# Coarse and fine geometric tables: partition-aligned weighting on Pool, with the swapped halves filled in by ScalarE

A Trainium2 kernel in raw Bass, reviewed for correctness before it was run.

## The reference

~~~python
import numpy as np
import jax
import jax.numpy as jnp
def _softmax(x, axis=-1):
    return jax.nn.softmax(x, axis=axis)
def _gelu(x):
    return jax.nn.gelu(x, approximate=True)
def _silu(x):
    return jax.nn.silu(x)
def _sigmoid(x):
    return jax.nn.sigmoid(x)
def _layernorm(x, axis=-1, eps=1e-05):
    m = jnp.mean(x, axis=axis, keepdims=True)
    v = jnp.var(x, axis=axis, keepdims=True)
    return (x - m) / jnp.sqrt(v + eps)
def _scatter_add(tgt, idx, src, axis=0):
    return tgt.at[idx].add(src)
def _segment_sum(src, seg, n):
    return jax.ops.segment_sum(src, seg, n)
kernel_name = 'mk_adaln_ffn_d1_seqx_r4_da1406'
def setup_inputs(seed: int=0):
    np.random.seed(seed)
    _w = jnp.asarray
    def _rec_inputs():
        import jax
        import jax.numpy as jnp
        _rk = jax.random.key(seed)
        x = -0.0003929 + 0.9999 * jax.random.normal(jax.random.fold_in(_rk, 1), (128, 64, 1024), jnp.float32)
        _lenS = 64 - jax.random.randint(jax.random.fold_in(_rk, 7), (128,), 0, max(1, 64 // 4) + 1, jnp.int32)
        _lenS2 = 64 - jax.random.randint(jax.random.fold_in(_rk, 8), (128,), 0, max(1, 64 // 4) + 1, jnp.int32)
        itok_B_8_3872 = jax.random.randint(jax.random.fold_in(_rk, 11), (128,), 8, 3873, jnp.int32)
        return (x, itok_B_8_3872)
    x, itok_B_8_3872 = _rec_inputs()
    def _L0_cond_setup():
        import math
        import jax, jax.numpy as jnp
        import numpy as np
        H, N, B, L = (64, 64, 16, 1024)
        DT_MIN, DT_MAX = (0.001, 0.1)
        def _get_kernel(log_dt, C, log_A_real, A_imag, length):
            Cc = C[..., 0] + 1j * C[..., 1]
            dt = jnp.exp(log_dt)
            A = -jnp.exp(log_A_real) + 1j * A_imag
            dtA = A * dt[:, None]
            P = dtA[:, :, None] * jnp.arange(length, dtype=jnp.float32)
            Cs = Cc * (jnp.exp(dtA) - 1.0) / A
            K = 2.0 * jnp.einsum('hn,hnl->hl', Cs, jnp.exp(P)).real
            return K
        key = jax.random.key(seed)
        ks = jax.random.split(key, 6)
        u = jax.random.normal(ks[0], (B, H, L), dtype=jnp.float32)
        length = jax.random.randint(ks[1], (B,), 0, L)
        log_dt = jax.random.uniform(ks[2], (H,), dtype=jnp.float32) * (math.log(DT_MAX) - math.log(DT_MIN)) + math.log(DT_MIN)
        C = jax.random.normal(ks[3], (H, N, 2), dtype=jnp.float32)
        log_A_real = jnp.log(0.5 * jnp.ones((H, N), dtype=jnp.float32))
        A_imag = math.pi * jnp.broadcast_to(jnp.arange(N, dtype=jnp.float32), (H, N))
        D = jax.random.normal(ks[4], (H,), dtype=jnp.float32)
        return {'u': u, 'length': length, 'log_dt': log_dt, 'C': C, 'log_A_real': log_A_real, 'A_imag': A_imag, 'D': D}
    _L0_cond_all = _L0_cond_setup()
    _L0_cond_in = {k: v for k, v in _L0_cond_all.items() if k in ('log_dt', 'C', 'log_A_real', 'A_imag', 'D')}
    del _L0_cond_all
    def _L0_ffn_setup():
        import jax, jax.numpy as jnp
        import numpy as np
        R = 16
        LORA_ALPHA = 16
        SCALING = LORA_ALPHA / R
        key = jax.random.key(seed)
        kx, kr, ka = jax.random.split(key, 3)
        B, S, D, DO, E = (4, 512, 1024, 1024, 8)
        x = jax.random.normal(kx, (B, S, D), dtype=jnp.float32)
        bound_r = 1.0 / np.sqrt(D)
        route_w = jax.random.uniform(kr, (E, D), jnp.float32, -bound_r, bound_r)
        bound_a = 1.0 / np.sqrt(D)
        A = jax.random.uniform(ka, (E, R, D), jnp.float32, -bound_a, bound_a)
        kb = jax.random.fold_in(key, 7)
        Bw = jax.random.normal(kb, (E, DO, R), dtype=jnp.float32) * 0.02
        return {'x': x, 'route_w': route_w, 'A': A, 'Bw': Bw}
    _L0_ffn_all = _L0_ffn_setup()
    _L0_ffn_in = {k: v for k, v in _L0_ffn_all.items() if k in ('route_w', 'A', 'Bw')}
    del _L0_ffn_all
    return {'x': x, 'itok_B_8_3872': itok_B_8_3872, 'L0_cond_log_dt': _L0_cond_in['log_dt'], 'L0_cond_C': _L0_cond_in['C'], 'L0_cond_log_A_real': _L0_cond_in['log_A_real'], 'L0_cond_A_imag': _L0_cond_in['A_imag'], 'L0_cond_D': _L0_cond_in['D'], 'L0_ffn_route_w': _L0_ffn_in['route_w'], 'L0_ffn_A': _L0_ffn_in['A'], 'L0_ffn_Bw': _L0_ffn_in['Bw']}
def reference(x, itok_B_8_3872, L0_cond_log_dt, L0_cond_C, L0_cond_log_A_real, L0_cond_A_imag, L0_cond_D, L0_ffn_route_w, L0_ffn_A, L0_ffn_Bw):
    import jax
    import jax.numpy as jnp
    def _L0_cond_ref(u, length, log_dt, C, log_A_real, A_imag, D):
        import math
        import jax, jax.numpy as jnp
        import numpy as np
        H, N, B, L = (64, 64, 16, 1024)
        DT_MIN, DT_MAX = (0.001, 0.1)
        def _get_kernel(log_dt, C, log_A_real, A_imag, length):
            Cc = C[..., 0] + 1j * C[..., 1]
            dt = jnp.exp(log_dt)
            A = -jnp.exp(log_A_real) + 1j * A_imag
            dtA = A * dt[:, None]
            P = dtA[:, :, None] * jnp.arange(length, dtype=jnp.float32)
            Cs = Cc * (jnp.exp(dtA) - 1.0) / A
            K = 2.0 * jnp.einsum('hn,hnl->hl', Cs, jnp.exp(P)).real
            return K
        Bq, Hq, Lq = u.shape
        mask = (jnp.arange(Lq) < length[:, None]).astype(u.dtype)
        u_m = u * mask[:, None, :]
        kernel = _get_kernel(log_dt, C, log_A_real, A_imag, Lq)
        n = 2 * Lq
        k_f = jnp.fft.rfft(kernel, n=n)
        u_f = jnp.fft.rfft(u_m, n=n)
        y = jnp.fft.irfft(u_f * k_f, n=n)[..., :Lq]
        y = y + u_m * D[:, None]
        return y * mask[:, None, :]
    def _L0_ffn_ref(x, route_w, A, Bw):
        import jax, jax.numpy as jnp
        import numpy as np
        R = 16
        LORA_ALPHA = 16
        SCALING = LORA_ALPHA / R
        logits = jnp.einsum('bsd,ed->bse', x, route_w)
        topk_v, topk_idx = jax.lax.top_k(logits, 1)
        E = logits.shape[-1]
        route_weight = jax.nn.one_hot(topk_idx[..., 0], E, dtype=logits.dtype) * topk_v
        h = jnp.einsum('bsd,erd->bser', x, A)
        wh = route_weight[..., None] * h
        out = jnp.einsum('bser,eor->bso', wh, Bw) * SCALING
        return out
    x = x + _L0_ffn_ref(_L0_cond_ref(x, itok_B_8_3872, L0_cond_log_dt, L0_cond_C, L0_cond_log_A_real, L0_cond_A_imag, L0_cond_D), L0_ffn_route_w, L0_ffn_A, L0_ffn_Bw)
    return x
_drawn_inputs = setup_inputs
def setup_inputs(seed=0):
    import zlib
    import numpy as np
    out = dict(_drawn_inputs(seed))
    spreads = {'L0_cond_log_A_real': (-0.6931471824645996, 0.2)}
    factors = {}
    for name, (base, spread) in spreads.items():
        noise = np.random.default_rng([zlib.crc32(name.encode()), seed]).standard_normal(out[name].shape)
        drawn = base * np.exp(spread * noise) if base else spread * noise
        out[name] = jnp.asarray(drawn.astype(out[name].dtype))
    for name, factor in factors.items():
        out[name] = (out[name] * factor).astype(out[name].dtype)
    return out
~~~

## The kernel before

This version failed with a data race:

~~~text
RaceCondition: Serialization hazard (Pool instruction with Q7 core 4 writing SBUF partitions 64-79 then Pool instruction with Q7 core 0 writing SBUF partitions 64-79): the earlier instruction is Pool instruction #34 and engine Pool is only synchronized with Pool instructions through #28 when the current instruction issues; two Q7 cores both reading, or both writing, the same 16 SBUF partitions at the same time can corrupt data and hang the Pool engine (seen on trn2 hardware). Make the Pool engine wait for the earlier instruction's completion before it issues the current one.
Earlier instruction:
I-701 :  PL TensorTensor wait:S[wave_done]>=1 out=[dt.float32@coarse_set:[[2048, 128], [1, 64]]] in=[dt.float32@wave_set:[[512, 128], [1, 64]], dt.float32@mag_set:[[2048, 128], [1, 64]]] op=AluOpType.mult  update:S[weighed]++1
Current instruction:
I-702 :  PL TensorTensor out=[dt.float32@coarse_set+132096:[[2048, 64], [1, 64]]] in=[dt.float32@wave_set:[[512, 64], [1, 64]], dt.float32@mag_set:[[2048, 64], [1, 64]]] op=AluOpType.mult  update:S[weighed]++1
~~~

Parts that the change does not touch are left out, as marked.

~~~python
import concourse.bass as bass
import numpy as np
from concourse import mybir
from contextlib import ExitStack
F32 = mybir.dt.float32
F32R = mybir.dt.float32r
I32 = mybir.dt.int32
ALU = mybir.AluOpType
ACT = mybir.ActivationFunctionType
AX = mybir.AxisListType
P = 128
ROUND = 12582912.0
TURN = 6.283185
def conv_ffn_kernel(nc, x, lens, log_dt, Cw, log_A_real, A_imag, D, route_w, Aw, Bw, out):
    B, H, L = x.shape
    N = A_imag.shape[1]
    E, R, _ = Aw.shape
    ER = E * R
    NB = L // P
    NE = NB // 2
    Q = 2 * P
    NS = NE - 1
    NW = ER + E
    HALF = L // 2
    G16 = 16
    assert B == P and 2 * N == P and ER == P and HALF == 512 and H % 8 == 0
    ctx = ExitStack()
    with ctx:
        def sb(name, shape, dt=F32):
            return ctx.enter_context(nc.sbuf_tensor(name, shape, dt))
        def bank(name):
            return ctx.enter_context(nc.psum_tensor(name, [P, 512], F32))
        def sem(name):
            return ctx.enter_context(nc.semaphore(name))
        ident = sb("ident", [P, P])
        twin = sb("twin", [P, P])
        grid16 = sb("grid16", [P, G16])
        desc = sb("desc", [P, E])
        quarter = sb("quarter", [P, 1])
        posn = sb("posn", [P, NB])
        lens_i = sb("lens_i", [P, P], I32)
        lens_f = sb("lens_f", [P, P])
        mask = sb("mask", [P, 2, NE, P])
        zeros = sb("zeros", [1, P])
        Dcol = sb("Dcol", [P, H])
        route_nat = sb("route_nat", [E, L])
        A_nat = sb("A_nat", [P, L])
        B_nat = sb("B_nat", [P, NB, ER])
        Wt = sb("Wt", [P, NB, NW])
        Bw_hi = sb("Bw_hi", [P, L], F32R)
        Bw_lo = sb("Bw_lo", [P, L], F32R)
        logs = sb("logs", [H, N + 1])
        A_im = sb("A_im", [H, N])
        C_nat = sb("C_nat", [H, N, 2])
        V, VH, VL, RHO = range(4)
        LR, M0, M1, BR, CK = range(5)
        pack1 = sb("pack1", [H, 4, 2, N])
        pack2 = sb("pack2", [H, 5, 2, N])
        tab1 = sb("tab1", [P, 4, H])
        tab2 = sb("tab2", [P, 5, H])
        FIRST = 4
        RHO_PARTS = [(0, FIRST), (FIRST, H // 2 - FIRST), (H // 2, H // 2)]
        COARSE, FINE = range(2)
        rho16 = sb("rho16", [P, H, G16])
        mag = sb("mag", [P, 2, H, G16])
        magN = sb("magN", [P, H, G16])
        coarse = sb("coarse", [P, 2, H, G16])
        fine = sb("fine", [P, 2, H, G16])
        ex = sb("ex", [H, 5, 2 * N])
        exps = sb("exps", [H, N + 1])
        w = sb("w", [H, N])
        w12 = sb("w12", [H, N], F32R)
        w2 = sb("w2", [H, N])
        v12 = sb("v12", [H, N], F32R)
        em1 = sb("em1", [H, N])
        sq = sb("sq", [H, 2, N])
        den = sb("den", [H, N])
        rden = sb("rden", [H, N])
        err = sb("err", [H, N])
        turns_of = sb("turns_of", [H, 2, N])
        Lm1 = sb("Lm1", [H, 2, N])
        Lre = sb("Lre", [H, N])
        prod = sb("prod", [H, 2, 2, N])
        cprod = sb("cprod", [H, 2, 2, N])
        Craw = sb("Craw", [H, 2, N])
        CA = sb("CA", [H, 2, N])
        warm = sb("warm", [P, 1])
        phase = sb("phase", [H, 2, N])
        rr = sb("rr", [H, 2 * N])
        er = sb("er", [H, 2 * N])
        sine = sb("sine", [H, 2, N])
        sine_half = sb("sine_half", [H, 2, N])
        cm1 = sb("cm1", [H, 2, N])
        xt = [sb(f"xt{s}", [P, L]) for s in range(4)]
        Xhi = [sb(f"Xhi{s}", [P, 2, HALF], F32R) for s in range(2)]
        Xlo = [sb(f"Xlo{s}", [P, 2, HALF], F32R) for s in range(2)]
        xeven = sb("xeven", [P, HALF])
        step_h = sb("step_h", [P, G16, G16])
        step_t = sb("step_t", [P, G16, G16])
        step_l = sb("step_l", [P, G16, G16])
        turns_h = sb("turns_h", [P, 2, G16, G16])
        turns_t = sb("turns_t", [P, 2, G16, G16])
        whole = sb("whole", [P, 2, G16, G16])
        frac1 = sb("frac1", [P, 2, G16, G16])
        frac2 = sb("frac2", [P, 2, G16, G16])
        fraction = sb("fraction", [P, 2, G16, G16])
        wave = sb("wave", [P, 2, G16, G16])
        both = sb("both", [P, 2, G16, G16])
        Grev = [sb(f"Grev{s}", [P, Q]) for s in range(2)]
        Ghi = [sb(f"Ghi{s}", [P, Q], F32R) for s in range(4)]
# ... lines 111 to 123 left out
        Y = sb("Y", [P, 2, NE, P])
        top = sb("top", [P, 1])
        rank = sb("rank", [P, E])
        best = sb("best", [P, 1])
# ... lines 128 to 132 left out
        kdram = nc.dram_tensor("kdram", [2, P + Q], F32, kind="Internal").ap()
# ... lines 134 to 140 left out
        def psK(h):
            return psX[h.n][0:2, 0:P] if h.n < 2 else psS[0:2, 384:384 + P]
        in_logs = sem("in_logs")
        in_par = sem("in_par")
# ... lines 145 to 157 left out
        pack2_done = sem("pack2_done")
        exps_set = sem("exps_set")
        den_set = sem("den_set")
        rden_set = sem("rden_set")
        ca_set = sem("ca_set")
        g_set = sem("g_set")
        tabs_turned = sem("tabs_turned")
        tab_done = sem("tab_done")
        rho_done = sem("rho_done")
        mag_done = sem("mag_done")
        mask_done = sem("mask_done")
        w_turned = sem("w_turned")
        w_done = sem("w_done")
        b_turned = sem("b_turned")
        bhi_set = sem("bhi_set")
        blo_set = sem("blo_set")
        x_in = [sem(f"x_in{s}") for s in range(4)]
        k_out = [sem(f"k_out{s}") for s in range(2)]
        t_in = [sem(f"t_in{s}") for s in range(2)]
        o_out = [sem(f"o_out{s}") for s in range(2)]
        steps_done = sem("steps_done")
        turns_done = sem("turns_done")
        whole_done = sem("whole_done")
        frac1_done = sem("frac1_done")
        frac2_done = sem("frac2_done")
        frac_done = sem("frac_done")
        wave_done = sem("wave_done")
        weighed = sem("weighed")
        both_done = sem("both_done")
        grev_done = sem("grev_done")
        ghi_done = sem("ghi_done")
        glo_done = sem("glo_done")
        mx_done = sem("mx_done")
        b_mm = sem("b_mm")
        kcol_done = sem("kcol_done")
        k_turned = sem("k_turned")
        krow_done = sem("krow_done")
        bhi_done = sem("bhi_done")
        blo_done = sem("blo_done")
        thi_done = sem("thi_done")
        tlo_done = sem("tlo_done")
        xt_done = sem("xt_done")
        xhi_done = sem("xhi_done")
        xeven_done = sem("xeven_done")
        xlo_even = sem("xlo_even")
        xlo_odd = sem("xlo_odd")
        s_mm = sem("s_mm")
        s0_copied = sem("s0_copied")
        brought_done = sem("brought_done")
        s_carried = sem("s_carried")
        shi_done = sem("shi_done")
        slo_done = sem("slo_done")
        y_mm = sem("y_mm")
        y_masked = sem("y_masked")
        z_mm = sem("z_mm")
        top_done = sem("top_done")
        rank_done = sem("rank_done")
# ... lines 215 to 223 left out
        class Head:
            def __init__(self, n):
                self.n = n
                self.half = n // 2
                self.quarter = n // 4
                self.s2 = n % 2
                self.s4 = n % 4
                self.there = 0 <= n < H
        class Part:
            def __init__(self, k, start, stop):
                self.k = k
                self.start = start
                self.n = stop - start
                self.heads = slice(start, stop)
        EDGES = [0, FIRST] + list(range(G16, H + 1, G16))
        parts = [Part(k, EDGES[k], EDGES[k + 1]) for k in range(len(EDGES) - 1)]
        def part_at(h):
            for part in parts[2:]:
                if part.start == h.n:
                    return part
# ... lines 244 to 246 left out
        def exponents(eng, start, n):
            heads = slice(start, start + n)
            eng.tensor_tensor(rho16[:, heads, :],
                              tab1[:, RHO, heads].rearrange("p (h a) -> p h a", a=1).to_broadcast([P, n, G16]),
                              grid16[:, :].rearrange("p (a g) -> p a g", a=1).to_broadcast([P, n, G16]),
                              ALU.mult).then_inc(rho_done, 1)
        def need(eng, s, count):
# ... lines 254 to 263 left out
        def _(sp):
# ... lines 265 to 272 left out
            def write_kernel(h):
                need(sp, krow_done, h.n + 1)
                need(sp, t_in[h.s2], h.half * 16)
                sp.dma_start(bass.AP(kdram.tensor, h.s2 * (P + Q), [[P, 2], [1, P]]),
                             krow[h.s2][:, :]).then_inc(k_out[h.s2], 16)
            def skew_kernel(h):
                need(sp, thi_done, h.n - 1)
                need(sp, tlo_done, h.n - 1)
                need(sp, k_out[h.s2], h.half * 16 + 16)
                sp.dma_start(Traw[h.s2][:, :],
                             bass.AP(kdram.tensor, h.s2 * (P + Q), [[1, P], [1, Q]])
                             ).then_inc(t_in[h.s2], 16)
            def store_half(h, j):
                need(sp, added, h.n * 2 + j + 1)
                half = slice(j * 512, (j + 1) * 512)
                sp.dma_start(bass.AP(out.tensor, h.n * L + j * 512, [[H * L, P], [1, 512]]),
                             ost[h.s2][:, half]).then_inc(o_out[h.s2], 16)
            def step(head):
                if head(2).there:
# ... lines 292 to 319 left out
        def _(pool):
# ... lines 321 to 323 left out
            pool.memset(twin[:, :], 0.0).then_inc(consts, 1)
            pool.iota(grid16[:, :], pattern=[[-1, G16]], base=G16 - 1, channel_multiplier=0,
                      allow_small_or_imprecise_dtypes=True).then_inc(consts, 1)
            pool.iota(desc[:, :], pattern=[[-1, E]], base=E, channel_multiplier=0,
# ... lines 328 to 347 left out
            pool.tensor_tensor(cprod[:, 1, :, :], C_parts, over(Ai), ALU.mult).then_inc(g_set, 1)
            pool.wait_ge(exps_set, 1)
            pool.tensor_tensor(sq[:, 0, :], ar, ar, ALU.mult).then_inc(g_set, 1)
            pool.wait_ge(g_set, 3)
            pool.tensor_tensor(den[:, :], sq[:, 0, :], sq[:, 1, :], ALU.add).then_inc(den_set, 1)
            pool.tensor_tensor(cprod[:, 0, :, :], C_parts, over(ar), ALU.mult).then_inc(g_set, 1)
            pool.wait_ge(g_set, 4)
            pool.tensor_tensor(Craw[:, 0, :], cprod[:, 0, 0, :], cprod[:, 1, 1, :], ALU.subtract).then_inc(g_set, 1)
            pool.tensor_tensor(Craw[:, 1, :], cprod[:, 0, 1, :], cprod[:, 1, 0, :], ALU.add).then_inc(g_set, 1)
            pool.wait_ge(g_set, 6)
            pool.wait_ge(tab_done, 1)
            def angle_steps(part):
                need(pool, turns_done, part.k * 4)
                need(pool, frac2_done, part.k * 2)
                for t, table in ((step_h, VH), (step_t, V), (step_l, VL)):
                    pool.tensor_tensor(t[:, 0:part.n, :],
                                       tab1[:, table, part.heads].rearrange("p (h a) -> p h a", a=1)
                                       .to_broadcast([P, part.n, G16]),
                                       grid16[:, :].rearrange("p (a g) -> p a g", a=1)
                                       .to_broadcast([P, part.n, G16]), ALU.mult).then_inc(steps_done, 1)
            def turn_parts(part):
                need(pool, whole_done, part.k + 1)
                need(pool, turns_done, part.k * 4 + 4)
                need(pool, frac2_done, part.k * 2)
                pool.tensor_tensor(frac1[:, :, 0:part.n, :], whole[:, :, 0:part.n, :],
                                   turns_h[:, :, 0:part.n, :], ALU.subtract).then_inc(frac1_done, 1)
            def weigh(part):
                need(pool, wave_done, part.k + 1)
                top, low = slice(0, N), slice(N, P)
                for dst, to, src, fr, by in (
                        (coarse[:, 0], slice(0, P), COARSE, slice(0, P), mag[:, COARSE]),
                        (coarse[:, 1], low, COARSE, top, mag[:, COARSE]),
                        (coarse[:, 1], top, COARSE, low, magN[:, :, :]),
                        (fine[:, 0], top, FINE, top, mag[:, FINE]),
                        (fine[:, 0], low, FINE, top, mag[:, FINE]),
                        (fine[:, 1], top, FINE, low, mag[:, FINE]),
                        (fine[:, 1], low, FINE, low, mag[:, FINE])):
                    pool.tensor_tensor(dst[to, part.heads, :], wave[fr, src, 0:part.n, :],
                                       by[fr, part.heads, :], ALU.mult).then_inc(weighed, 1)
            def g_table(h):
                need(pool, weighed, 7 * sum(part.start <= h.n for part in parts))
                need(pool, grev_done, h.n)
                wide = [P, 2, G16, G16]
                pool.tensor_tensor(
                    both[:, :, :, :],
                    coarse[:, :, h.n, :].rearrange("p t (a b) -> p t a b", b=1).to_broadcast(wide),
                    fine[:, :, h.n, :].rearrange("p t (a b) -> p t a b", a=1).to_broadcast(wide),
                    ALU.mult).then_inc(both_done, 1)
                need(pool, both_done, h.n + 1)
                need(pool, b_mm, h.n - 1)
                need(pool, ghi_done, h.n - 1)
                need(pool, glo_done, h.n - 1)
                pool.tensor_tensor(Grev[h.s2][:, :], both[:, 0, :, :].rearrange("p a b -> p (a b)"),
                                   both[:, 1, :, :].rearrange("p a b -> p (a b)"), ALU.add).then_inc(grev_done, 1)
            def g_lo(h):
                need(pool, ghi_done, h.n + 1)
                need(pool, y_mm, (h.n - 3) * 2)
                pool.tensor_tensor(Glo[h.s4][:, :], Grev[h.s2][:, ::-1], Ghi[h.s4][:, :].bitcast(F32),
                                   ALU.subtract).then_inc(glo_done, 1)
            def t_lo(h):
                need(pool, thi_done, h.n + 1)
                need(pool, y_mm, (h.n - 1) * 2)
                pool.tensor_tensor(Tlo[h.s2][:, :, :].rearrange("p a b -> p (a b)"), Traw[h.s2][:, ::-1],
                                   Thi[h.s2][:, :, :].rearrange("p a b -> p (a b)").bitcast(F32),
                                   ALU.subtract).then_inc(tlo_done, 1)
            def x_lo(h):
                need(pool, xeven_done, h.n + 1)
                need(pool, y_mm, (h.n - 1) * 2)
                pool.tensor_tensor(Xlo[h.s2][:, 0, :], xeven[:, :], Xhi[h.s2][:, 0, :].bitcast(F32),
# ... lines 417 to 419 left out
                need(pool, y_mm, (h.n - 1) * 2)
                pool.tensor_tensor(Slo[h.s2][:, :], Sf[h.s2][:, :], Shi[h.s2][:, :].bitcast(F32),
                                   ALU.subtract).then_inc(slo_done, 1)
            def step(head):
                if head(0).there and not is_head(head(0), 0):
                    s_lo(head(0))
                if head(1).there:
                    x_lo(head(1))
                if head(3).there:
                    g_table(head(3))
                if head(1).there:
                    t_lo(head(1))
                if head(3).there:
                    g_lo(head(3))
                if part_at(head(11)):
                    angle_steps(part_at(head(11)))
                if part_at(head(8)):
                    turn_parts(part_at(head(8)))
                if part_at(head(5)):
                    weigh(part_at(head(5)))
            first = [Head(n) for n in range(4)]
            angle_steps(parts[0])
            exponents(pool, *RHO_PARTS[1])
            turn_parts(parts[0])
            pool.wait_ge(rden_set, 2)
            pool.tensor_tensor(CA[:, :, :], Craw[:, :, :], over(rden[:, :]), ALU.mult).then_inc(ca_set, 1)
            exponents(pool, *RHO_PARTS[2])
            angle_steps(parts[1])
            pool.wait_ge(mag_done, 3)
            weigh(parts[0])
            g_table(first[0])
            x_lo(first[0])
            g_table(first[1])
            g_lo(first[0])
            g_lo(first[1])
            turn_parts(parts[1])
            t_lo(first[0])
            g_table(first[2])
            pool.wait_ge(mag_done, 6)
            weigh(parts[1])
            s_lo(first[0])
            g_lo(first[2])
            run_steps(step)
        @block.scalar
        def _(act):
            with nc.allow_non_contiguous_dma(reason="64 numbers"):
                act.dma_start(logs[:, N:N + 1], log_dt.rearrange("(h a) -> h a", a=1)).then_inc(in_logs, 16)
            act.wait_ge(cols_set, 2)
            act.activation(warm[:, :], quarter[:, :], ACT.Sin)
            def turns(part):
                need(act, steps_done, part.k * 3 + 3)
                need(act, frac1_done, part.k)
                need(act, whole_done, part.k)
                for size, scale in ((COARSE, float(G16)), (FINE, 1.0)):
                    act.activation(turns_h[:, size, 0:part.n, :], step_h[:, 0:part.n, :], ACT.Identity,
                                   scale=scale, bias=quarter[:, :]).then_inc(turns_done, 1)
                    act.activation(turns_t[:, size, 0:part.n, :], step_t[:, 0:part.n, :], ACT.Identity,
                                   scale=scale, bias=quarter[:, :]).then_inc(turns_done, 1)
            def sines(part):
                need(act, frac_done, part.k + 1)
                need(act, weighed, part.k * 7)
                act.activation(wave[:, :, 0:part.n, :], fraction[:, :, 0:part.n, :], ACT.Sin,
                               scale=TURN).then_inc(wave_done, 1)
            def magnitudes(heads):
                act.activation(mag[:, COARSE, heads, :], rho16[:, heads, :], ACT.Exp,
                               scale=float(G16)).then_inc(mag_done, 1)
                act.activation(mag[:, FINE, heads, :], rho16[:, heads, :], ACT.Exp).then_inc(mag_done, 1)
                need(act, mag_done, 1 if heads.start == 0 else 4)
                act.activation(magN[N:P, heads, :], mag[N:P, COARSE, heads, :], ACT.Copy,
                               scale=-1.0).then_inc(mag_done, 1)
            def g_hi(h):
                need(act, grev_done, h.n + 1)
                need(act, y_mm, (h.n - 3) * 2)
                act.activation(Ghi[h.s4][:, :], Grev[h.s2][:, ::-1], ACT.Copy).then_inc(ghi_done, 1)
            def m_matrix(h):
                need(act, b_mm, h.n - 1)
                for j, table in enumerate((M0, M1)):
                    act.activation(Mx[h.s2][:, j * N:(j + 1) * N], twin[:, j * N:(j + 1) * N], ACT.Copy,
                                   scale=col(tab2[:, table, :], h)).then_inc(mx_done, 1)
                act.activation(Mx[h.s2][:, P:P + 1], col(tab2[:, CK, :], h), ACT.Copy).then_inc(mx_done, 1)
            def b_hi(h):
                need(act, b_mm, h.n + 1)
                need(act, k_turned, h.n - 1)
                act.activation(kcol[h.s2][:, 0:1], psB[:, 0, P:P + 1], ACT.Copy).then_inc(kcol_done, 1)
                act.activation(kcol[h.s2][:, 1:2], psB[:, 1, P:P + 1], ACT.Identity,
                               bias=Dcol[:, h.n:h.n + 1]).then_inc(kcol_done, 1)
                need(act, s_mm, h.n - 1)
                act.activation(Bhi[h.s2][:, :, :], psB[:, :, 0:P], ACT.Copy).then_inc(bhi_done, 1)
            def k_row(h):
                need(act, k_turned, h.n + 1)
                need(act, k_out[h.s2], h.half * 16)
                act.activation(krow[h.s2][:, :], psK(h), ACT.Copy).then_inc(krow_done, 1)
            def t_hi(h):
                need(act, t_in[h.s2], h.half * 16 + 16)
                need(act, y_mm, (h.n - 1) * 2)
                act.activation(Thi[h.s2][:, :, :].rearrange("p a b -> p (a b)"), Traw[h.s2][:, ::-1],
                               ACT.Copy).then_inc(thi_done, 1)
            def x_hi(h, j):
                need(act, xt_done, h.n * 2 + j + 1)
                need(act, y_mm, (h.n - 1) * 2)
                act.activation(eo(Xhi[h.s2], j), psX[j][:, :], ACT.Copy).then_inc(xhi_done, 1)
            def x_even(h):
                need(act, xlo_even, h.n)
                act.activation(xeven[:, :], psX[0][:, :], ACT.Copy).then_inc(xeven_done, 1)
            def store(h):
                need(act, added, h.n * 2 + 2)
                act.dma_start(bass.AP(out.tensor, h.n * L, [[H * L, P], [1, L]]),
                              ost[h.s2][:, :]).then_inc(o_out[h.s2], 16)
            def first_state(h):
                need(act, s_mm, h.n + 1)
                need(act, shi_done, h.n - 1)
                need(act, slo_done, h.n - 1)
                act.activation(Sf[h.s2][:, 0:P], psS[:, 0:P], ACT.Copy).then_inc(s0_copied, 1)
            def s_hi(h):
                need(act, s_carried, h.n * 2 + 2)
                need(act, y_mm, (h.n - 1) * 2)
                act.activation(Shi[h.s2][:, :], Sf[h.s2][:, :], ACT.Copy).then_inc(shi_done, 1)
            def w_hi(h):
                need(act, wh_turned, h.n + 1)
                need(act, up_mm, (h.n - 1) * 2)
                act.activation(whi[h.s2][:, :], psWh, ACT.Copy).then_inc(whi_done, 1)
            def step(head):
                if head(0).there and not is_head(head(0), 0):
                    first_state(head(0))
                if part_at(head(10)):
                    turns(part_at(head(10)))
                if part_at(head(6)):
                    sines(part_at(head(6)))
                if head(3).there:
                    m_matrix(head(3))
                if head(-2).there:
                    store(head(-2))
                if head(1).there and not is_head(head(0), 0):
                    x_hi(head(1), 0)
                    x_hi(head(1), 1)
                if head(0).there and not is_head(head(0), 0):
                    s_hi(head(0))
                if head(1).there and not is_head(head(0), 0):
                    x_even(head(1))
                if head(2).there:
                    b_hi(head(2))
                if head(-1).there:
                    w_hi(head(-1))
                if head(2).there:
                    k_row(head(2))
                if head(1).there:
                    t_hi(head(1))
                if head(3).there:
                    g_hi(head(3))
            first = [Head(n) for n in range(4)]
            x_hi(first[0], 0)
            x_hi(first[0], 1)
            x_even(first[0])
            act.wait_ge(tabs_turned, 1)
            act.activation(tab1[:, :, :], psY[0][:, 0:4 * H].rearrange("p (t h) -> p t h", h=H),
                           ACT.Copy).then_inc(tab_done, 1)
            act.wait_ge(tab_done, 1)
            turns(parts[0])
            act.wait_ge(phases_done, 1)
            act.activation(sine[:, :, :], phase[:, :, :], ACT.Sin, scale=TURN).then_inc(sines_done, 1)
            act.activation(sine_half[:, :, :], phase[:, :, :], ACT.Sin, scale=TURN / 2).then_inc(sines_done, 1)
            sines(parts[0])
            act.wait_ge(rho_done, 1)
            magnitudes(parts[0].heads)
            act.wait_ge(rho_done, 3)
            magnitudes(slice(FIRST, H))
            turns(parts[1])
            act.wait_ge(tabs_turned, 2)
            act.activation(tab2[:, :, :], psY[1][:, 0:5 * H].rearrange("p (t h) -> p t h", h=H),
                           ACT.Copy).then_inc(tab_done, 1)
            act.wait_ge(tab_done, 2)
            m_matrix(first[0])
            m_matrix(first[1])
            act.wait_ge(in_D, 16)
            b_hi(first[0])
            k_row(first[0])
            g_hi(first[0])
            b_hi(first[1])
            k_row(first[1])
            g_hi(first[1])
            sines(parts[1])
            for j in range(2):
                act.wait_ge(b_turned, j + 1)
                act.activation(Bw_hi[:, j * 512:(j + 1) * 512], psY[j][:, :],
                               ACT.Copy).then_inc(bhi_set, 1)
            t_hi(first[0])
            first_state(first[0])
            m_matrix(first[2])
            x_hi(first[1], 0)
            x_hi(first[1], 1)
            x_even(first[1])
            s_hi(first[0])
            g_hi(first[2])
            run_steps(step)
        @block.vector
        def _(dve):
            count = [0]
            def link(ins, but=0):
                count[0] += 1
                ins.then_inc(v_set, 1)
                dve.wait_ge(v_set, count[0] - but)
            TS, TT, STT = dve.tensor_scalar, dve.tensor_tensor, dve.scalar_tensor_tensor
            LOG2E, LN2_HI, LN2_LO = 1.4426950408889634, 0.693359375, -2.12194440e-4
            TAYLOR = (1 / 720, 1 / 120, 1 / 24, 1 / 6, 0.5, 1.0)
            def horner(p, r, c):
                return STT(p, p, c, r, ALU.add, ALU.mult)
            v, k, r, p, t = (ex[:, j, 0:N + 1] for j in range(5))
            dve.memset(quarter[0:N, :], -0.25).then_inc(cols_set, 1)
            dve.memset(quarter[N:P, :], 0.0).then_inc(cols_set, 1)
            dve.wait_ge(in_logs, 32)
            link(TS(v, logs[:, :], 88.0, -87.0, ALU.min, ALU.max))
            link(TS(k, v, LOG2E, ROUND, ALU.mult, ALU.add))
            link(TS(k, k, ROUND, None, ALU.subtract))
            link(STT(r, k, -LN2_HI, v, ALU.mult, ALU.add))
            link(STT(r, k, -LN2_LO, r, ALU.mult, ALU.add))
            link(TS(p, r, 1.0 / 5040, None, ALU.mult))
            link(horner(p, r, TAYLOR[0]))
            link(horner(p, r, TAYLOR[1]), 1)
            link(TS(t.bitcast(I32), k, 127.0, None, ALU.add), 1)
            link(horner(p, r, TAYLOR[2]), 1)
# ... lines 640 to 709 left out
            def fractions(part):
                need(dve, frac1_done, part.k + 1)
                need(dve, frac_done, part.k)
                for size, scale in ((COARSE, float(G16)), (FINE, 1.0)):
                    dve.scalar_tensor_tensor(frac2[:, size, 0:part.n, :], step_l[:, 0:part.n, :], scale,
                                             frac1[:, size, 0:part.n, :], ALU.mult, ALU.add).then_inc(frac2_done, 1)
            def clamp(part):
                need(dve, frac2_done, part.k * 2 + 2)
# ... lines 718 to 725 left out
            def largest(h):
                need(dve, z_mm, h.n + 1)
                need(dve, gate_done, h.n)
                dve.reduce_max(top[:, :], psZ[:, 0:E], axis=AX.X).then_inc(top_done, 1)
            def first_largest(h):
                need(dve, top_done, h.n + 1)
                dve.scalar_tensor_tensor(rank[:, :], psZ[:, 0:E], top[:, :], desc[:, :],
                                         ALU.is_equal, ALU.mult).then_inc(rank_done, 1)
            def first_best(h):
                need(dve, rank_done, h.n + 1)
                dve.reduce_max(best[:, :], rank[:, :], axis=AX.X).then_inc(best_done, 1)
            def gates(h):
                need(dve, best_done, h.n + 1)
                need(dve, wh_done, h.n)
                dve.tensor_scalar(gate[:, :], rank[:, :], best[:, :], top[:, :],
                                  ALU.is_equal, ALU.mult).then_inc(gate_done, 1)
            def gated(h):
# ... lines 743 to 748 left out
            def carry(h):
                need(dve, s0_copied, h.n + 1)
                for j in range(NS - 1):
                    need(dve, s_carried, h.n * 2 + j)
                    old, new = slice(j * P, (j + 1) * P), slice((j + 1) * P, (j + 2) * P)
                    for to, fr in ((slice(0, N), slice(N, P)), (slice(N, P), slice(0, N))):
                        dve.scalar_tensor_tensor(brought[to, :], Sf[h.s2][fr, old],
                                                 tab2[fr, BR, h.n:h.n + 1], psS[to, new],
                                                 ALU.mult, ALU.add).then_inc(brought_done, 1)
                    need(dve, brought_done, h.n * 4 + j * 2 + 2)
# ... lines 759 to 776 left out
            def add(h, j):
                need(dve, up_mm, h.n * 2 + j + 1)
                need(dve, x_in[h.s4], h.quarter * 16 + 16)
                need(dve, o_out[h.s2], h.half * 16)
                half = slice(j * 512, (j + 1) * 512)
                dve.tensor_tensor(ost[h.s2][:, half], psO[j][:, :], xt[h.s4][:, half],
                                  ALU.add).then_inc(added, 1)
            def step(head):
# ... lines 785 to 790 left out
                if head(-1).there:
                    first_largest(head(-1))
                if part_at(head(9)):
                    whole_turns(part_at(head(9)))
                if part_at(head(7)):
                    fractions(part_at(head(7)))
                    clamp(part_at(head(7)))
                if head(-1).there:
                    first_best(head(-1))
# ... lines 800 to 813 left out
            first = [Head(n) for n in range(4)]
            whole_turns(parts[0])
            dve.wait_ge(v_set, count[0])
            dve.wait_ge(sines_done, 2)
# ... lines 818 to 822 left out
            link(STT(Lm1[:, 0, :], e1, -1.0, em1[:, :], ALU.add, ALU.add), 1)
            fractions(parts[0])
            clamp(parts[0])
            dve.wait_ge(ca_set, 1)
            link(TT(prod[:, 1, :, :], CA[:, :, :], over(Lm1[:, 1, :]), ALU.mult), 1)
# ... lines 828 to 839 left out
            x_lo(first[0])
            whole_turns(parts[1])
            dve.wait_ge(w_turned, 1)
            dve.tensor_copy(Wt[:, 0:4, E:NW], psZ[:, :].rearrange("p (c w) -> p c w", w=P)).then_inc(w_done, 1)
# ... lines 844 to 851 left out
            b_lo(first[1])
            fractions(parts[1])
            clamp(parts[1])
            for j in range(2):
                dve.wait_ge(bhi_set, j + 1)
# ... lines 857 to 862 left out
        def _(pe):
            def three(dst, pairs, first, last):
                n = 3 * len(pairs)
                i = 0
                for (ah, al), (bh, bl) in pairs:
                    for a, b in ((ah, bh), (ah, bl), (al, bh)):
                        mm = pe.matmul(dst, a, b, start=first and i == 0, stop=last and i == n - 1,
                                       skip_group_check=True)
                        i += 1
                return mm
            def turn_x(h, j):
                need(pe, x_in[h.s4], h.quarter * 16 + 16)
                need(pe, *((xlo_odd, h.n) if j else (xeven_done, h.n)))
                if is_head(h, 1):
                    pe.wait_ge(krow_done, j + 1)
# ... lines 878 to 912 left out
            def turn_k(h):
                need(pe, kcol_done, h.n * 2 + 2)
                need(pe, krow_done, h.n)
                if h.n < 2:
                    need(pe, *((xlo_odd, 1) if h.n else (xeven_done, 1)))
                need(pe, s_carried, (h.n - 1) * 2)
                pe.transpose(psK(h), kcol[h.s2][:, :], ident[:, :]).then_inc(k_turned, 1)
            def within(h, j, behind):
                need(pe, thi_done, h.n + 1)
                need(pe, tlo_done, h.n + 1)
                T = [(Thi[h.s2][:, j, :], Tlo[h.s2][:, j, :]) for j in range(2)]
                X = [(Xhi[h.s2][:, j, :], Xlo[h.s2][:, j, :]) for j in range(2)]
# ... lines 925 to 932 left out
            def from_states(h):
# ... lines 934 to 936 left out
                for j in range(2):
                    G = tuple(g[h.s4][:, j * P:(j + 1) * P] for g in (Ghi, Glo))
# ... lines 939 to 944 left out
            def up(h, ahead):
# ... lines 946 to 949 left out
                for j in range(2):
                    need(pe, added, h.n * 2 - 1 + j)
                    half = slice(j * 512, (j + 1) * 512)
                    three(psO[j][:, :], [((whi[h.s2][:, :], wlo[h.s2][:, :]),
                                          (Bw_hi[:, half], Bw_lo[:, half]))],
                          True, True).then_inc(up_mm, 1)
            def step(head):
# ... lines 957 to 992 left out
            for c in range(NB):
                cols = slice((c % 4) * P, (c % 4 + 1) * P)
                pe.transpose((psO[1] if c // 4 else psZ)[:, cols], A_nat[:, c * P:(c + 1) * P], ident[:, :])
            for c in range(NB):
                last = pe.transpose(psS[:, c * E:(c + 1) * E], route_nat[:, c * P:(c + 1) * P],
# ... lines 998 to 1004 left out
            for c in range(NB):
                cols = slice((c % 4) * P, (c % 4 + 1) * P)
                if c % 4 == 0:
                    pe.wait_ge(tab_done, c // 4 + 1)
# ... lines 1009 to 1015 left out
_INS = ['x', 'itok_B_8_3872', 'L0_cond_log_dt', 'L0_cond_C', 'L0_cond_log_A_real', 'L0_cond_A_imag',
        'L0_cond_D', 'L0_ffn_route_w', 'L0_ffn_A', 'L0_ffn_Bw']
def kernel(**inputs):
# ... lines 1019 to 1024 left out
    for name in _INS:
        a = _np.ascontiguousarray(inputs[name])
        arrays[f"in_{name}_dram"] = a
        args.append(nc.dram_tensor(f"in_{name}_dram", a.shape, _mybir.dt.from_np(a.dtype), kind="ExternalInput").ap())
    shape = inputs['x'].shape
    args.append(nc.dram_tensor("out_0_dram", shape, _mybir.dt.float32, kind="ExternalOutput").ap())
# ... lines 1031 to 1034 left out
~~~

## The change

The change removes the Pool multiplies that read one half of the partitions and write the other, which the race detector had refused. Pool now makes only the three products whose inputs and output share partitions. ScalarE copies them across the halves in `mirror`, with scale -1.0 where the negated imaginary part is wanted, so `magN` is no longer needed. A new semaphore `mirrored` gates `g_table`, and the counts on `weighed` and `mag_done` are adjusted to match.

~~~diff
--- before.py
+++ after.py
@@ -62,9 +62,8 @@
         RHO_PARTS = [(0, FIRST), (FIRST, H // 2 - FIRST), (H // 2, H // 2)]
         COARSE, FINE = range(2)
         rho16 = sb("rho16", [P, H, G16])
         mag = sb("mag", [P, 2, H, G16])
-        magN = sb("magN", [P, H, G16])
         coarse = sb("coarse", [P, 2, H, G16])
         fine = sb("fine", [P, 2, H, G16])
         ex = sb("ex", [H, 5, 2 * N])
         exps = sb("exps", [H, N + 1])
@@ -182,8 +181,9 @@
         frac2_done = sem("frac2_done")
         frac_done = sem("frac_done")
         wave_done = sem("wave_done")
         weighed = sem("weighed")
+        mirrored = sem("mirrored")
         both_done = sem("both_done")
         grev_done = sem("grev_done")
         ghi_done = sem("ghi_done")
         glo_done = sem("glo_done")
@@ -372,21 +372,14 @@
                 pool.tensor_tensor(frac1[:, :, 0:part.n, :], whole[:, :, 0:part.n, :],
                                    turns_h[:, :, 0:part.n, :], ALU.subtract).then_inc(frac1_done, 1)
             def weigh(part):
                 need(pool, wave_done, part.k + 1)
-                top, low = slice(0, N), slice(N, P)
-                for dst, to, src, fr, by in (
-                        (coarse[:, 0], slice(0, P), COARSE, slice(0, P), mag[:, COARSE]),
-                        (coarse[:, 1], low, COARSE, top, mag[:, COARSE]),
-                        (coarse[:, 1], top, COARSE, low, magN[:, :, :]),
-                        (fine[:, 0], top, FINE, top, mag[:, FINE]),
-                        (fine[:, 0], low, FINE, top, mag[:, FINE]),
-                        (fine[:, 1], top, FINE, low, mag[:, FINE]),
-                        (fine[:, 1], low, FINE, low, mag[:, FINE])):
-                    pool.tensor_tensor(dst[to, part.heads, :], wave[fr, src, 0:part.n, :],
-                                       by[fr, part.heads, :], ALU.mult).then_inc(weighed, 1)
+                for to, half, table, size in ((slice(0, P), 0, coarse, COARSE), (slice(0, N), 0, fine, FINE),
+                                              (slice(N, P), 1, fine, FINE)):
+                    pool.tensor_tensor(table[to, half, part.heads, :], wave[to, size, 0:part.n, :],
+                                       mag[to, size, part.heads, :], ALU.mult).then_inc(weighed, 1)
             def g_table(h):
-                need(pool, weighed, 7 * sum(part.start <= h.n for part in parts))
+                need(pool, mirrored, 4 * sum(part.start <= h.n for part in parts))
                 need(pool, grev_done, h.n)
                 wide = [P, 2, G16, G16]
                 pool.tensor_tensor(
                     both[:, :, :, :],
@@ -444,9 +437,9 @@
             pool.wait_ge(rden_set, 2)
             pool.tensor_tensor(CA[:, :, :], Craw[:, :, :], over(rden[:, :]), ALU.mult).then_inc(ca_set, 1)
             exponents(pool, *RHO_PARTS[2])
             angle_steps(parts[1])
-            pool.wait_ge(mag_done, 3)
+            pool.wait_ge(mag_done, 2)
             weigh(parts[0])
             g_table(first[0])
             x_lo(first[0])
             g_table(first[1])
@@ -454,9 +447,9 @@
             g_lo(first[1])
             turn_parts(parts[1])
             t_lo(first[0])
             g_table(first[2])
-            pool.wait_ge(mag_done, 6)
+            pool.wait_ge(mag_done, 4)
             weigh(parts[1])
             s_lo(first[0])
             g_lo(first[2])
             run_steps(step)
@@ -476,18 +469,22 @@
                     act.activation(turns_t[:, size, 0:part.n, :], step_t[:, 0:part.n, :], ACT.Identity,
                                    scale=scale, bias=quarter[:, :]).then_inc(turns_done, 1)
             def sines(part):
                 need(act, frac_done, part.k + 1)
-                need(act, weighed, part.k * 7)
+                need(act, weighed, part.k * 3)
                 act.activation(wave[:, :, 0:part.n, :], fraction[:, :, 0:part.n, :], ACT.Sin,
                                scale=TURN).then_inc(wave_done, 1)
             def magnitudes(heads):
                 act.activation(mag[:, COARSE, heads, :], rho16[:, heads, :], ACT.Exp,
                                scale=float(G16)).then_inc(mag_done, 1)
                 act.activation(mag[:, FINE, heads, :], rho16[:, heads, :], ACT.Exp).then_inc(mag_done, 1)
-                need(act, mag_done, 1 if heads.start == 0 else 4)
-                act.activation(magN[N:P, heads, :], mag[N:P, COARSE, heads, :], ACT.Copy,
-                               scale=-1.0).then_inc(mag_done, 1)
+            def mirror(part):
+                need(act, weighed, part.k * 3 + 3)
+                top, low = slice(0, N), slice(N, P)
+                for table, to, half, fr, scale in ((coarse, low, 1, top, 1.0), (coarse, top, 1, low, -1.0),
+                                                   (fine, low, 0, top, 1.0), (fine, top, 1, low, 1.0)):
+                    act.activation(table[to, half, part.heads, :], table[fr, half if table is fine else 0, part.heads, :],
+                                   ACT.Copy, scale=scale).then_inc(mirrored, 1)
             def g_hi(h):
                 need(act, grev_done, h.n + 1)
                 need(act, y_mm, (h.n - 3) * 2)
                 act.activation(Ghi[h.s4][:, :], Grev[h.s2][:, ::-1], ACT.Copy).then_inc(ghi_done, 1)
@@ -544,8 +541,10 @@
                 if part_at(head(10)):
                     turns(part_at(head(10)))
                 if part_at(head(6)):
                     sines(part_at(head(6)))
+                if part_at(head(4)):
+                    mirror(part_at(head(4)))
                 if head(3).there:
                     m_matrix(head(3))
                 if head(-2).there:
                     store(head(-2))
@@ -580,8 +579,9 @@
             act.activation(sine_half[:, :, :], phase[:, :, :], ACT.Sin, scale=TURN / 2).then_inc(sines_done, 1)
             sines(parts[0])
             act.wait_ge(rho_done, 1)
             magnitudes(parts[0].heads)
+            mirror(parts[0])
             act.wait_ge(rho_done, 3)
             magnitudes(slice(FIRST, H))
             turns(parts[1])
             act.wait_ge(tabs_turned, 2)
@@ -607,8 +607,9 @@
             m_matrix(first[2])
             x_hi(first[1], 0)
             x_hi(first[1], 1)
             x_even(first[1])
+            mirror(parts[1])
             s_hi(first[0])
             g_hi(first[2])
             run_steps(step)
         @block.vector
~~~

## The check

The check is the build for the chip, then a run in the instruction-level simulator with its race detector on. The run must end, and the outputs must be finite and agree with the reference within bounds. The ways it can end:

A. it passes
B. a data race: two accesses to the same memory (SBUF, PSUM or DRAM) that nothing orders, a PSUM bank conflict among them
C. a semaphore race: a wait that different increments can meet, or an increment or clear that is not ordered with a wait and can change what the wait sees
D. deadlock or hang: instructions wait on each other for ever, whether the build finds the cycle, the simulator stops, or the run times out
E. NaN or inf turns up in an output or on the way
F. wrong values: finite, but they differ from the reference by more than the check allows
G. a read of memory that was never written or still holds another tile's data, or an access out of bounds
H. the build refuses the kernel: no space, an operand or instruction that the hardware rules do not allow, or a check of the builder such as low-precision accumulation
I. the chip stops the program with an error

## The review, before the run

**Values.** The old seven products and the new three plus four copies agree.
- `coarse[low,1]` was wave[top]·mag[top], which is `coarse[top,0]`.
- `coarse[top,1]` was wave[low]·(-mag[low]), now a copy of `coarse[low,0]` with scale -1.0, which is exact.
- `fine[low,0]` copies `fine[top,0]`, and `fine[top,1]` copies `fine[low,1]`.
- `half if table is fine else 0` selects the source half correctly in all four cases. Every region that `g_table` reads is written.

**Counts.**
- `magnitudes` now gives 2 increments per call. Pool waits for 2, then 4, and ACT is the only incrementer.
- `weighed` rises by 3 per part. `sines` waits for `part.k * 3`, so `wave` is not overwritten before its last reader. `mirror` waits for `part.k * 3 + 3`.
- `mirrored` rises by 4 per part. The edges are 0, 4, 16, 32, 48, 64. Heads 0 to 3 need 4, and heads 4 to 15 need 8.

**Ordering around the mirror.** The four activations read only Pool-written regions and write the other four, so there is no dependency inside the group. `g_table` reads Pool-written halves as well. Its wait on `mirrored` carries ACT's wait on `weighed` back to Pool.

**Deadlock.**
- `mirror(parts[0])` follows `magnitudes(parts[0].heads)`, which supplies the two increments that Pool's `weigh(parts[0])` needs. Pool's other needs (`rden_set`, `frac2_done`, `turns_done`) come from DVE and from earlier ACT work.
- `mirror(parts[1])` needs Pool to pass `t_lo(first[0])` and `g_table(first[2])`. Those need `t_hi(first[0])` and `mirrored` 4, both earlier on ACT.
- In the loop, the part starting at 16 is weighed at the end of Pool step 11, mirrored in ACT step 12 and first read in Pool step 13. No cycle found.

**Space and rules.** Removing `magN` frees 4 KiB per partition, and one semaphore is added. ACT operands start at partition 0 or 64 with matching [64, n, 16] shapes.

**Pool against Pool: least trusted.** `weigh` issues three instructions with no wait between them: `slice(0, P)`, `slice(0, N)`, `slice(N, P)`. The question is which Q7 core serves partitions 64-79 in the third.

The earlier message describes input at partition 0 and output at `coarse_set+132096`, which is 64·2048+1024, as "Q7 core 0 writing SBUF partitions 64-79". So the core is not chosen by the output partition. Two readings remain.
- The core follows the input partition. Then the third product runs on cores 4 to 7, and the change is clean. The Trainium skill's GPSIMD Engine Reference leans this way when it says each core works on its native 16 partitions.
- The core follows the channel index counted from the instruction's start partition. Then `slice(N, P)` runs on cores 0 to 3, with core 0 on partitions 64-79. Core 4 handles those partitions in the first product, which spans all 128.

The message also warns of two cores "both reading" one group. That arises naturally under the second reading and hardly at all under the first. The Trainium skill's page on DVE operands and state says that on VectorE, channels are counted from each instruction's start partition. Pool very likely shares that convention.

Under it, the third product conflicts with the first in its reads of `wave` and `mag` and in its writes to partitions 64-127. Core 0 may reach the third product while core 4, idle in the second, is still in the first. Pool's last synchronisation is the wait on `wave_done`, before all three. Matching input to output partitions removes the shift but not the change of start partition. Later parts repeat the pattern, and the next step's full-height `s_lo` follows the offset product unsynchronised.

A wait on `weighed` before the `slice(N, P)` product, and another before the next full-height instruction, would close it. Full-height products for both tables would also avoid it.

**Unchanged and partly unseen.** `act.wait_ge(rho_done, 1)` waits on a semaphore that more than one engine raises. The failed run had already passed that point.

Chances: A 0.28, B 0.60, C 0.03, D 0.04, E 0.01, F 0.02, G 0.01, H 0.01, I 0.00
Forecast: B

## The result

The version failed with a data race.

~~~text
RaceCondition: Serialization hazard (Pool instruction with Q7 core 4 reading SBUF partitions 64-79 then Pool instruction with Q7 core 0 reading SBUF partitions 64-79): the earlier instruction is Pool instruction #34 and engine Pool is only synchronized with Pool instructions through #28 when the current instruction issues; two Q7 cores both reading, or both writing, the same 16 SBUF partitions at the same time can corrupt data and hang the Pool engine (seen on trn2 hardware). Make the Pool engine wait for the earlier instruction's completion before it issues the current one.
Earlier instruction:
I-701 :  PL TensorTensor wait:S[wave_done]>=1 out=[dt.float32@coarse_set:[[2048, 128], [1, 64]]] in=[dt.float32@wave_set:[[512, 128], [1, 64]], dt.float32@mag_set:[[2048, 128], [1, 64]]] op=AluOpType.mult  update:S[weighed]++1
Current instruction:
I-703 :  PL TensorTensor out=[dt.float32@fine_set+132096:[[2048, 64], [1, 64]]] in=[dt.float32@wave_set+33024:[[512, 64], [1, 64]], dt.float32@mag_set+132096:[[2048, 64], [1, 64]]] op=AluOpType.mult  update:S[weighed]++1
~~~

## The repair

A later version passed the same check. Against the failing version:

~~~diff
--- before.py
+++ after.py
@@ -367,22 +367,21 @@
                                        .to_broadcast([P, part.n, G16]), ALU.mult).then_inc(steps_done, 1)
             def turn_parts(part):
                 need(pool, whole_done, part.k + 1)
                 need(pool, turns_done, part.k * 4 + 4)
                 need(pool, frac2_done, part.k * 2)
                 pool.tensor_tensor(frac1[:, :, 0:part.n, :], whole[:, :, 0:part.n, :],
                                    turns_h[:, :, 0:part.n, :], ALU.subtract).then_inc(frac1_done, 1)
             def weigh(part):
                 need(pool, wave_done, part.k + 1)
-                for to, half, table, size in ((slice(0, P), 0, coarse, COARSE), (slice(0, N), 0, fine, FINE),
-                                              (slice(N, P), 1, fine, FINE)):
-                    pool.tensor_tensor(table[to, half, part.heads, :], wave[to, size, 0:part.n, :],
-                                       mag[to, size, part.heads, :], ALU.mult).then_inc(weighed, 1)
+                for table, half, size in ((coarse, 0, COARSE), (fine, 0, FINE), (fine, 1, FINE)):
+                    pool.tensor_tensor(table[:, half, part.heads, :], wave[:, size, 0:part.n, :],
+                                       mag[:, size, part.heads, :], ALU.mult).then_inc(weighed, 1)
             def g_table(h):
                 need(pool, mirrored, 4 * sum(part.start <= h.n for part in parts))
                 need(pool, grev_done, h.n)
                 wide = [P, 2, G16, G16]
                 pool.tensor_tensor(
                     both[:, :, :, :],
                     coarse[:, :, h.n, :].rearrange("p t (a b) -> p t a b", b=1).to_broadcast(wide),
                     fine[:, :, h.n, :].rearrange("p t (a b) -> p t a b", a=1).to_broadcast(wide),
                     ALU.mult).then_inc(both_done, 1)
~~~

## Why

**The fault.** In the failing version, `weigh` issues three Pool multiplies from one loop. They cover partitions `slice(0, P)`, `slice(0, N)` and `slice(N, P)`. The only wait is `need(pool, wave_done, part.k + 1)`, before the first of them.

The instructions in the message are the first and third products of `weigh(parts[0])`. I-701 carries the wait `S[wave_done]>=1` and covers 128 partitions. Its free size is 64, which is 4 heads times 16.

I-703 writes at `fine_set+132096`. A partition of `fine` is 2·64·16 = 2048 elements, so 132096 = 64·2048 + 1024, which is partition 64, half 1. Its input `wave_set+33024` is 64·512 + 256, which is partition 64, the `FINE` block. `mag_set+132096` is partition 64, `FINE`, in the same way. Input and output therefore share partitions.

**How the message arises.** In I-701, which starts at partition 0, core 4 serves partitions 64-79. In I-703, which starts at partition 64, the message gives 64-79 to core 0. The core is counted from the instruction's own start partition. Nothing between the two makes Pool wait for I-701, so Pool is synchronised only through #28 while I-701 is #34.

Two different cores may then read partitions 64-79 at the same time. The bytes do not overlap: one instruction reads the `COARSE` block and the other the `FINE` block. The objection is about the 16-partition group and the core, not about stale data.

The failure before the change was of the same kind. I-702 read from partition 0 and wrote from partition 64, and core 0 was named for 64-79. That message fits a core chosen by the input partition as well as one counted from the start. The new message, with inputs starting at 64, rules the first reading out. The change removed the partition shift but kept an instruction that starts at partition 64.

**The repair.** The new loop runs over `(coarse, 0, COARSE), (fine, 0, FINE), (fine, 1, FINE)` and uses `[:, ...]` for output and both inputs. All three products start at partition 0 and cover 128 partitions, so core k keeps partitions 16k to 16k+15 in each. No group passes from one core to another, so this hazard calls for no wait between them. This is a cure, because the overlap of two cores can no longer occur among these three products.

The extra work writes products into `fine[low, 0]` and `fine[top, 1]` that are not the wanted values. `mirror` overwrites both. Of `fine` it reads only `fine[top, 0]` and `fine[low, 1]`, and it starts after `need(act, weighed, part.k * 3 + 3)`, so the second write is ordered. There are still three increments of `weighed`, so no count elsewhere moves. The passing run confirms this. Every changed line belongs to the cure.

**Another way.** A Pool wait on the first product's `weighed` increment before the `slice(N, P)` product should also order this pair (not run).

**What is not settled.** The runs do not show whether the two cores would have overlapped in time. They also do not show why the checker named reading rather than writing, since I-701 and I-703 both write partitions 64-79 too.

## On a chip

The tool message says that two Q7 cores both reading, or both writing, the same 16 partitions at the same time can corrupt data and hang the Pool engine, and that this was seen on trn2 hardware. The Trainium skill's GPSIMD Engine Reference agrees that consecutive Pool instructions are no barrier between cores. This kernel was not run on a chip, so whether its timing would bring the cores together is not shown.

## The review in hindsight

The review named the cause and the letter. The step that decided it was setting out two readings of the earlier message and preferring "The core follows the channel index counted from the instruction's start partition". It supported that with the message's own words about two cores "both reading" and with the VectorE convention of counting channels from the start partition. The observation that Pool's last synchronisation is the wait on `wave_done` then made it a conflict. It also named full-height products, which is the repair.

One remark was not established: "the next step's full-height `s_lo` follows the offset product unsynchronised". `s_lo` subtracts `Shi`, which `s_hi` writes. On ScalarE, `mirror(parts[1])` stands before `s_hi(first[0])`, and in `step` the mirror also stands before `s_hi`. `mirror` waits for all three increments of `weighed`. If `s_lo` waits for `shi_done`, as `g_lo` does for `ghi_done`, Pool is already synchronised there. The second wait the review proposed would then be unnecessary. The forecast did not depend on it.

## What to carry to other kernels

For Pool instructions that follow each other without a wait, compare start partitions as well as the partitions touched. An instruction starting at 64 gives partitions 64-79 to core 0, where a full-height one gives them to core 4, and disjoint bytes do not excuse it. Matching input to output partitions is not enough; check also that the instructions share a start partition, or that Pool waits for the earlier one. Where a later step overwrites the unwanted half, computing the full height can remove the offset start; check that a semaphore orders the overwrite, that the extra input partitions have been written, and that nothing reads the unwanted values.
